# A change to a kernel

A Trainium2 kernel in raw Bass. Each change is traced through the code before it is run; then its result is given, and at the end why.

## The inputs

The reference program's inputs, by name, type and shape:

~~~text
L0_attn_hidden_states: float32 [2, 4096, 256]
L0_attn_W_in: float32 [256, 1288]
L0_attn_conv_w: float32 [768, 4]
L0_attn_conv_b: float32 [768]
L0_attn_dt_bias: float32 [8]
L0_attn_A_log: float32 [8]
L0_attn_D: float32 [8]
L0_attn_rms_w: float32 [512]
L0_attn_W_out: float32 [512, 256]
L0_attn_ln_g: float32 [256]
L0_attn_ln_b: float32 [256]
L0_ffn_weight: float32 [256, 256]
L0_ffn_aux_weight1: float32 [256, 256]
L0_ffn_aux_weight2: float32 [256, 256]
L0_ffn_bias: float32 [256]
~~~

## The kernel

This version passes the check below. Parts that the changes do not touch are left out, as marked.

~~~python
from contextlib import ExitStack
import numpy as np
import concourse.bass as bass
from concourse import mybir
F32 = mybir.dt.float32
F32R = mybir.dt.float32r
ALU = mybir.AluOpType
ACT = mybir.ActivationFunctionType
P = 128
D = 256
DI = 512
H = 8
HD = DI // H
NS = 128
CONV = DI + 2 * NS
TAPS = 4
KD = D // P
KI = DI // P
CT = CONV // P
NG = CT // 2
Q = 2
HALO = TAPS - 1
EPS = 1e-5
BIG = -1e30
BUF = 3
FB = D + H
# ... lines 27 to 33 stand in the diff
    fit = np.polynomial.Chebyshev.fit(w, 2 * np.arctanh(s) / s, LOG_TERMS - 1, domain=[0, 1 / 9])
    return [float(c) for c in fit.convert(kind=np.polynomial.Polynomial).coef]
def program(nc, x, w_in, conv_w, conv_b, dt_bias, a_log, d_skip, rms_w, w_out, ln_g, ln_b,
            f1t, f2t, f3, f_bias, out):
    steps = x.shape[1] // P
    x_t = x.rearrange("q t d -> t q d")
    out_t = out.rearrange("q t d -> t q d")
    logc = log1p_coefficients()
    with ExitStack() as ctx:
        def sb(name, shape, dt=F32):
            return ctx.enter_context(nc.sbuf_tensor(name, shape, dt))
        def sem(name):
            return ctx.enter_context(nc.semaphore(name))
        def sems(name, n):
            return [sem(f"{name}{i}") for i in range(n)]
        ring0, ring1, e_bank0, e_bank1, xt_bank, bg_bank, yoff_bank, yd_bank = [
            ctx.enter_context(nc.psum_tensor(n, [P, 512], F32))
            for n in ("ring0", "ring1", "e_bank0", "e_bank1", "xt_bank", "bg_bank", "yoff_bank", "yd_bank")]
# ... lines 52 to 66 left out
        brow = sb("brow", [LO + 1, FB])
        bias_r = sb("bias_r", [LO + 1, FB], F32R)
        ones_r = sb("ones_r", [LO + 1, P], F32R)
        wo = sb("wo", [P, KI, D])
# ... lines 71 to 77 stand in the diff
        ident = sb("ident", [P, P])
# ... lines 79 to 81 left out
        after = sb("after", [P, P])
# ... lines 83 to 86 left out
        xn = sb("xn", [P, BUF, Q, D])
        raw = sb("raw", [P, BUF, CT, Q, HALO + P])
# ... lines 89 to 91 left out
        dts = sb("dts", [P, BUF, Q * H])
        exs = sb("exs", [P, BUF, 3 * Q * H])
        obuf = sb("obuf", [P, BUF, Q, D])
# ... lines 95 to 97 left out
        ft = sb("ft", [P, Q, D])
        st1 = sb("st1", [P, Q, 6])
        mv1 = sb("mv1", [P, Q, 2])
# ... lines 101 to 111 stand in the diff
        pb = sb("pb", [P, Q * H])
        a48 = sb("a48", [P, LO + Q * H])
# ... lines 114 to 129 left out
        rr = sb("rr", [P, Q])
        yts = sb("yts", [P, Q, KI, P])
        hh = sb("hh", [P, Q, D])
# ... lines 133 to 141 left out
        s_f23 = sem("s_f23")
        s_f23s = sem("s_f23s")
        s_f123 = sem("s_f123")
        s_an = sem("s_an")
        s_apart = sem("s_apart")
        x_loaded = sems("x_loaded", BUF)
        stored = sems("stored", BUF)
        st1_done, mv1_done, ve1_done, rs1_done, xn_done = map(sem, ("st1_done", "mv1_done", "ve1_done", "rs1_done", "xn_done"))
# ... lines 150 to 158 stand in the diff
         o_in_psum, h_done, st2_done, mv2_done, ve2_done, rs2_done, hn_done, hg_done, out_done) = (
            sems(n, Q) for n in (
                "xt2_in_psum", "xsb_done", "xdt_done", "xw_done", "xd_done", "sdec_done", "bg_in_psum", "bg_read",
                "yoff_in_psum", "t1_done", "t2_done", "st_in_psum", "state_done", "yd_in_psum", "y_done", "yg_done",
                "ss_done", "sse_done", "rr_done", "yt_in_psum", "yts_done", "o_in_psum", "h_done", "st2_done",
                "mv2_done", "ve2_done", "rs2_done", "hn_done", "hg_done", "out_done"))
        e_in_psum, e_done, m_done = ([sems(f"{n}{q}_", 2) for q in range(Q)] for n in ("e_in_psum", "e_done", "m_done"))
        def after_step(eng, event, step):
            if isinstance(step, int) and step < 0:
                return
# ... lines 169 to 183 stand in the diff
            return ap.unsqueeze(2).to_broadcast([P, H, HD])
        def count16(k, b):
            if isinstance(k, int):
                return 16 * (k // BUF + 1)
            return (k - b) // BUF * 16 + 16
# ... lines 189 to 194 stand in the diff
                load(j, j, slice(j * P, (j + 1) * P))
            loads = [
                (win[:, :, :], w_in.rearrange("(k p) n -> p k n", p=P)),
                (f1s[:, :, :], f1t.rearrange("(k p) n -> p k n", p=P)),
                (f2s[:, :, :], f2t.rearrange("(k p) n -> p k n", p=P)),
# ... lines 200 to 206 stand in the diff
                sp.dma_start(dst, src).then_inc(s_load, 16)
            sp.wait_ge(s_gp, 1)
# ... lines 209 to 236 stand in the diff
            g.memset(brow[:, :], 0.0).then_inc(s_gp, 1)
# ... lines 238 to 242 left out
            g.memset(a48[:, :], 0.0).then_inc(s_gp, 1)
# ... lines 244 to 261 left out
            def layer_norm_scale(k):
                after_step(pool, mv1_done, k)
                apart(pool)
                g.tensor_scalar(ve1[:, :], mv1[:, :, 1], EPS, 1.0, ALU.add, ALU.mult).then_inc(ve1_done, 1)
                after_step(pool, ve1_done, k)
                g.tensor_tensor(rs1[:, :], ve1[:, :], nhalf[:, :], ALU.pow).then_inc(rs1_done, 1)
            def halo(k, b):
                for c in range(NG):
                    after_step(pool, raw_done[c], k - 1)
                pb_ = (b - 1) % BUF
# ... lines 272 to 315 stand in the diff
                g.tensor_tensor(res[:, b], res[:, b], lnb[:, :].unsqueeze(1).to_broadcast([P, Q, D]), ALU.add)\
                    .then_inc(res_done, 1)
# ... lines 318 to 333 stand in the diff
                after_step(pool, t1_done[q], k)
                after_step(pool, xd_done[q], k)
                g.tensor_tensor(t2[:, q], t1[:, q], xd[:, q], ALU.add).then_inc(t2_done[q], 1)
            def rms_scale(k, q):
                after_step(pool, ss_done[q], k)
                apart(pool)
                g.tensor_scalar(sse[:, q:q + 1], ss[:, q:q + 1], 1.0 / DI, EPS, ALU.mult, ALU.add).then_inc(sse_done[q], 1)
                after_step(pool, sse_done[q], k)
                g.tensor_tensor(rr[:, q:q + 1], sse[:, q:q + 1], nhalf[:, 0:1], ALU.pow).then_inc(rr_done[q], 1)
            def last_norm_scale(k, q):
                after_step(pool, mv2_done[q], k)
                apart(pool)
                g.tensor_scalar(ve2[:, q:q + 1], mv2[:, q, 1:2], EPS, 1.0, ALU.add, ALU.mult).then_inc(ve2_done[q], 1)
                after_step(pool, ve2_done[q], k)
# ... lines 348 to 387 stand in the diff
            v = nc.vector
            dve.wait_ge(s_load, 16 * n_loads)
            dve.wait_ge(s_an, 1)
            v.tensor_scalar(a_neg[:, :], a_neg[:, :], -1.0, None, ALU.mult).then_inc(s_split, 1)
            parts = [(win[:, :, 0:DI], ZC, DI, 0.5), (win[:, :, DI:DI + CONV], CC, CONV, 1.0),
                     (win[:, :, DI + CONV:DI + CONV + H], FC + D, H, 1.0)]
            for src, at, n, scale in parts:
                v.tensor_scalar(wh[:, :, at:at + n], src, scale, None, ALU.mult).then_inc(s_dv, 1)
# ... lines 396 to 417 left out
            for m, bank in enumerate((ring0, ring1)):
                dve.wait_ge(s_dv, 5 + m)
                last = v.tensor_tensor(wl[:, m, FC:FC + D], bank[:, 0:D], wh[:, m, FC:FC + D].bitcast(F32), ALU.subtract)
            last.then_inc(s_split, 1)
            dve.wait_ge(s_split, 2)
            def norm_stats(k, b):
                dve.wait_ge(x_loaded[b], count16(k, b))
# ... lines 425 to 430 stand in the diff
                    last = v.bn_aggr(mv1[:, q], st1[:, q])
                last.then_inc(mv1_done, 1)
            def norm_apply(k, b):
                after_step(dve, rs1_done, k)
                for q in range(Q):
                    last = v.tensor_scalar(xn[:, b, q], xin[:, b, q], mv1[:, q, 0:1], rs1[:, q:q + 1],
                                           ALU.subtract, ALU.mult)
                last.then_inc(xn_done, 1)
            def low_part(k):
                after_step(dve, xh_done, k)
# ... lines 441 to 462 stand in the diff
                v.scalar_tensor_tensor(out=xs[:, b, part].rearrange("p c q t -> p (c q t)"),
                                       in0=xs[:, b, part].rearrange("p c q t -> p (c q t)"), scalar=1.0,
                                       in1=u[:, part].rearrange("p c q t -> p (c q t)"),
                                       op0=ALU.add, op1=ALU.mult).then_inc(xs_done[c], 1)
            def gates(k, b, q):
                after_step(dve, zt_done[q], k)
# ... lines 469 to 477 stand in the diff
                                rows[LO:LO + Q * H, :].bitcast(F32), ALU.subtract).then_inc(rows_done, 1)
            def x_times_dt(k, b, q):
                after_step(dve, xsb_done[q], k)
                v.tensor_tensor(heads(xdt[:, q]), heads(xsb[:, q]), per_head(dts[:, b, q * H:(q + 1) * H]), ALU.mult)\
                    .then_inc(xdt_done[q], 1)
# ... lines 483 to 489 left out
            def scale_off(k, b, q):
                after_step(dve, yoff_in_psum[q], k)
                v.tensor_tensor(heads(t1[:, q]), heads(yoff_bank[:, :]), per_head(exs[:, b, q * H:(q + 1) * H]), ALU.mult)\
                    .then_inc(t1_done[q], 1)
            def new_state(k, q):
                after_step(dve, st_in_psum[q], k)
                after_step(dve, sdec_done[q], k)
                v.tensor_tensor(state[:, q], xt_bank[:, :], sdec[:, q], ALU.add).then_inc(state_done[q], 1)
            def add_diag(k, q):
                after_step(dve, yd_in_psum[q], k)
                after_step(dve, t2_done[q], k)
                v.tensor_tensor(y[:, q], yd_bank[:, :], t2[:, q], ALU.add).then_inc(y_done[q], 1)
            def apply_gate(k, b, q):
                after_step(dve, y_done[q], k)
                v.tensor_tensor(yg[:, q], y[:, q], gate[:, b, q], ALU.mult).then_inc(yg_done[q], 1)
# ... lines 505 to 516 stand in the diff
            def last_apply(k, q):
# ... lines 518 to 574 stand in the diff
            s = nc.scalar
            act.wait_ge(s_load, 16 * n_loads)
            s.activation(a_neg[:, :], a_neg[:, :], ACT.Exp).then_inc(s_an, 1)
            act.wait_ge(s_split, 2)
            def high_part(k):
                after_step(act, xt_in_psum, k)
                s.activation(xh[:, :, :, :].rearrange("p k q t -> p (k q t)"), ring1[:, :], ACT.Copy).then_inc(xh_done, 1)
            def branch(k, q):
                after_step(act, f_in_psum[q], k)
                bank = (ring0, ring1)[q]
                if q == 0:
                    after_step(act, res_chain, k - 1)
                s.activation(ft[:, q], bank[:, 0:D], ACT.Tanh)
                s.activation(v16[:, q], bank[:, D:FB], ACT.Copy).then_inc(f_read[q], 1)
# ... lines 589 to 601 stand in the diff
                after_step(act, z_in_psum[q], k)
                bank = (ring1, ring0)[q]
                s.activation(gate[:, b, q], bank[:, :], ACT.Tanh).then_inc(zt_done[q], 1)
            def sums(k, b):
                after_step(act, sums_in_psum, k)
                s.activation(exs[:, b], bg_bank[:, 0:3 * Q * H], ACT.Exp)
                s.mul(ncs[:, :], bg_bank[:, 0:Q * H], -1.0)
                s.activation(rows[:, :], bg_bank[0:LO + Q * H, 64:64 + P], ACT.Copy).then_inc(sums_read, 1)
            def x_tokens(k, q):
                after_step(act, xt2_in_psum[q], k)
                s.activation(xsb[:, q], xt_bank[:, :], ACT.Copy).then_inc(xsb_done[q], 1)
            def b_and_g(k, q):
                after_step(act, bg_in_psum[q], k)
                s.activation(btg[:, q], bg_bank[:, 0:2 * P], ACT.Copy).then_inc(bg_read[q], 1)
            def decay(k, q, half):
# ... lines 617 to 620 left out
                for j in range(4):
                    h = 4 * half + j
                    last = s.activation(el[:, q, h], e_bank[half][:, j * P:(j + 1) * P], ACT.Exp,
                                        bias=ncs[:, q * H + h:q * H + h + 1])
                last.then_inc(e_done[q][half], 1)
            def square(k, q):
                after_step(act, yg_done[q], k)
                s.activation(junk[:, :], yg[:, q], ACT.Square, accum_out=ss[:, q:q + 1]).then_inc(ss_done[q], 1)
# ... lines 629 to 667 stand in the diff
            mul, tr = nc.tensor.matmul, nc.tensor.transpose
            pe.wait_ge(s_load, 16 * n_loads)
            for m, bank in enumerate((ring0, ring1)):
                for kd in range(KD):
                    last = mul(bank[:, 0:D], f2s[:, kd, m * P:(m + 1) * P], f3s[:, kd], start=kd == 0, stop=kd == KD - 1)
                last.then_inc(s_f23, 1)
            pe.wait_ge(s_f23s, KD)
            for m, bank in enumerate((ring0, ring1)):
                for kd in range(KD):
                    last = mul(bank[:, 0:D], f1s[:, kd, m * P:(m + 1) * P], f23[:, kd], start=kd == 0, stop=kd == KD - 1)
# ... lines 678 to 692 left out
            def conv_project(k, c):
# ... lines 694 to 700 left out
                for i, ct in enumerate((2 * c, 2 * c + 1)):
# ... lines 702 to 706 left out
                    last = split_products(bank[:, i * Q * P:(i + 1) * Q * P], pairs)
                last.then_inc(c_in_psum[c], 1)
            def z_project(k, q):
                after_step(pe, raw_done[1 + q], k)
                cols = slice(ZC, ZC + DI)
                pairs = []
                for kd in range(KD):
                    pairs += [(xh[:, kd, q], wh[:, kd, cols]), (xh[:, kd, q], wl[:, kd, cols]), (xl[:, kd, q], wh[:, kd, cols])]
# ... lines 715 to 721 stand in the diff
                pairs = []
                for kd in range(KD):
                    pairs += [(xh[:, kd, q], wh[:, kd, cols]), (xh[:, kd, q], wl[:, kd, cols]), (xl[:, kd, q], wh[:, kd, cols])]
                split_products(bank, pairs, first=False).then_inc(f_in_psum[q], 1)
            def sums(k):
# ... lines 727 to 729 left out
                mul(bg_bank[:, 0:n], upto[:, :], a48[:, 0:n], start=True, stop=True)
                mul(bg_bank[:, n:2 * n], after[:, :], a48[:, 0:n], start=True, stop=True)
                mul(bg_bank[:, 2 * n:3 * n], ones[:, :], a48[:, 0:n], start=True, stop=True)
# ... lines 733 to 739 stand in the diff
            def b_and_g(k, b, q):
# ... lines 741 to 747 left out
            def exponents(k, q, half):
# ... lines 749 to 751 left out
                bank = e_bank[half]
                mul(bank[:, :], ident_r[:, :], mask_r[:, :], start=True, stop=False)
                for j in range(4):
# ... lines 755 to 765 stand in the diff
            def y_diag(k, q):
                after_step(pe, yts_done[1 - q], k - 1 + q)
                after_step(pe, xdt_done[q], k)
                for h in range(H):
                    if h % 4 == 0:
                        after_step(pe, m_done[q][h // 4], k)
                    last = mul(yd_bank[:, h * HD:(h + 1) * HD], mm[:, q, h], xdt[:, q, h * HD:(h + 1) * HD],
                               start=True, stop=True)
                last.then_inc(yd_in_psum[q], 1)
            def transpose_y(k, q):
                after_step(pe, yg_done[q], k)
# ... lines 777 to 836 stand in the diff
    import concourse.bacc as _bacc
# ... lines 838 to 867 left out
~~~

## The check

Each version is built for the chip and then run in the instruction-level simulator with its race detector on. The run must end, and the outputs must be finite and agree with the reference within bounds. A version can fail by a data race, a semaphore race, a deadlock, NaN or inf, wrong values, a read of memory that it has not written, or a refusal by the build. The simulator fills memory that was never written with NaN and refuses most reads of bytes that still belong to an earlier tile.

## Change 1, to the kernel above

~~~diff
--- before.py
+++ after.py
@@ -27,7 +27,8 @@
 ZC, CC, FC = 0, DI, DI + CONV
 WC = FC + FB
 LO = 32
-LOG_TERMS = 7
+LOG_TERMS = 6
+SOFT_STEPS = LOG_TERMS + 7
 def log1p_coefficients():
     w = (1 - np.cos(np.pi * (np.arange(64) + 0.5) / 64)) / 18
     s = np.sqrt(w)
@@ -71,7 +72,7 @@
         rmsw = sb("rmsw", [P, KI])
         cw = sb("cw", [P, CT, TAPS])
         cb = sb("cb", [P, CT])
-        a_neg = sb("a_neg", [P, H])
+        a_neg = sb("a_neg", [P, Q * H])
         d_bc = sb("d_bc", [P, H])
         lng = sb("lng", [P, D])
         lnb = sb("lnb", [P, D])
@@ -101,11 +102,11 @@
         ve1 = sb("ve1", [P, Q])
         rs1 = sb("rs1", [P, Q])
         v16 = sb("v16", [P, Q, H])
-        m2 = sb("m2", [P, Q * H])
         nab = sb("nab", [P, Q * H])
         ee = sb("ee", [P, Q * H])
         den = sb("den", [P, Q * H])
         rc = sb("rc", [P, Q * H])
+        relu = sb("relu", [P, Q * H])
         sv = sb("sv", [P, Q * H])
         ww = sb("ww", [P, Q * H])
         pa = sb("pa", [P, Q * H])
@@ -150,9 +151,10 @@
         xt_in_psum, xh_done, xl_done = map(sem, ("xt_in_psum", "xh_done", "xl_done"))
         f_in_psum, f_read, z_in_psum, zt_done, gate_done = (sems(n, Q) for n in ("f_in_psum", "f_read", "z_in_psum", "zt_done", "gate_done"))
         c_in_psum, raw_done, th_done, xs_done = (sems(n, NG) for n in ("c_in_psum", "raw_done", "th_done", "xs_done"))
-        tap_done = [sems(f"tap_done{t}_", NG) for t in range(TAPS)]
-        halo_done, m2_done, nab_done, ee_done, den_done, rc_done = map(sem, ("halo_done", "m2_done", "nab_done", "ee_done", "den_done", "rc_done"))
-        log_chain, a_done, res_chain, res_done = map(sem, ("log_chain", "a_done", "res_chain", "res_done"))
+        tap_done = [sems(f"tap_done{t}_", NG) for t in range(HALO)]
+        halo_done, ee_done = map(sem, ("halo_done", "ee_done"))
+        soft = sems("soft", SOFT_STEPS - 1)
+        a_done, res_chain, res_done = map(sem, ("a_done", "res_chain", "res_done"))
         sums_in_psum, sums_read, rows_done, w16_done = map(sem, ("sums_in_psum", "sums_read", "rows_done", "w16_done"))
         (xt2_in_psum, xsb_done, xdt_done, xw_done, xd_done, sdec_done, bg_in_psum, bg_read, yoff_in_psum, t1_done,
          t2_done, st_in_psum, state_done, yd_in_psum, y_done, yg_done, ss_done, sse_done, rr_done, yt_in_psum, yts_done,
@@ -169,15 +171,19 @@
             eng.wait_ge(event, step + 1)
         def apart(eng):
             eng.sem_inc(s_apart, 1)
+        def live(step):
+            return not isinstance(step, int) or 0 <= step < steps
+        def before(k, q):
+            return (k, 0) if q else (k - 1, 1)
+        first, last = BUF, (steps - 2) // BUF * BUF
         def passes(eng, one_pass):
-            for k in range(-2, BUF):
-                one_pass(k, k % BUF, k + 2 < steps, k >= -1, k >= 0)
-            full = (steps - 2) // BUF
-            with eng.Fori(1, full) as i:
+            for k in range(-2, first):
+                one_pass(k, k % BUF)
+            with eng.Fori(first // BUF, last // BUF) as i:
                 for b in range(BUF):
-                    one_pass(i * BUF + b, b, True, True, True)
-            for k in range(full * BUF, steps):
-                one_pass(k, k % BUF, k + 2 < steps, k + 1 < steps, True)
+                    one_pass(i * BUF + b, b)
+            for k in range(last, steps + 1):
+                one_pass(k, k % BUF)
         def heads(ap):
             return ap.rearrange("p (h c) -> p h c", h=H)
         def per_head(ap):
@@ -189,6 +195,8 @@
         block = ctx.enter_context(nc.Block())
         @block.sync
         def _(sp):
+            for b in range(BUF):
+                sp.sem_inc(stored[b], 16)
             def load(step, b, rows_at):
                 sp.dma_start(xin[:, b], x_t[rows_at, :, :]).then_inc(x_loaded[b], 16)
             for j in range(BUF):
@@ -200,7 +208,8 @@
                 (f3s[:, :, :], f3.rearrange("(k p) n -> p k n", p=P)),
                 (wo[:, :, :], w_out.rearrange("(k p) n -> p k n", p=P)),
                 (rmsw[:, :], rms_w), (cw[:, :, :], conv_w.rearrange("(k p) n -> p k n", p=P)), (cb[:, :], conv_b),
-                (a_neg[:, :], a_log.partition_broadcast(P)), (d_bc[:, :], d_skip.partition_broadcast(P)),
+                (a_neg[:, 0:H], a_log.partition_broadcast(P)),
+                (a_neg[:, H:2 * H], a_log.partition_broadcast(P)), (d_bc[:, :], d_skip.partition_broadcast(P)),
                 (lng[:, :], ln_g.partition_broadcast(P)), (lnb[:, :], ln_b.partition_broadcast(P)),
             ]
             for dst, src in loads:
@@ -209,28 +218,29 @@
             for row in (0, LO):
                 sp.dma_start(brow[row:row + 1, 0:D], f_bias.rearrange("(a n) -> a n", a=1)).then_inc(s_load, 16)
                 sp.dma_start(brow[row:row + 1, D:FB], dt_bias.rearrange("(a n) -> a n", a=1)).then_inc(s_load, 16)
-            def one_pass(k, b, has_l, has_f, has_s):
-                if has_f and (not isinstance(k, int) or k + 1 + BUF < steps):
+            def rows_of(step):
+                return slice(step * P, (step + 1) * P) if isinstance(step, int) else bass.ds(step * P, P)
+            def one_pass(k, b, loads_on=True):
+                b1 = (b + 1) % BUF
+                if live(k + 1) and loads_on and live(k + 1 + BUF):
                     after_step(sp, res_done, k + 1)
-                    nb = (b + 1) % BUF
-                    load(k + 4, nb, bass.ds((k + 1 + BUF) * P, P) if not isinstance(k, int)
-                         else slice((k + 1 + BUF) * P, (k + 2 + BUF) * P))
-                if has_s:
-                    after_step(sp, out_done[0], k)
-                    after_step(sp, out_done[1], k)
-                    at = slice(k * P, (k + 1) * P) if isinstance(k, int) else bass.ds(k * P, P)
-                    sp.dma_start(out_t[at, :, :], obuf[:, b]).then_inc(stored[b], 16)
-            for k in range(-2, BUF):
-                one_pass(k, k % BUF, True, k >= -1, k >= 0)
-            full = (steps - 1 - BUF) // BUF
-            with sp.Fori(1, full) as i:
+                    load(k + 1 + BUF, b1, rows_of(k + 1 + BUF))
+                if live(k - 1):
+                    after_step(sp, out_done[0], k - 1)
+                    after_step(sp, out_done[1], k - 1)
+                    bo = (b - 1) % BUF
+                    sp.dma_start(out_t[rows_of(k - 1), :, :], obuf[:, bo]).then_inc(stored[bo], 16)
+            stop = (steps - 1 - BUF) // BUF * BUF
+            for k in range(-2, first):
+                one_pass(k, k % BUF)
+            with sp.Fori(first // BUF, stop // BUF) as i:
                 for b in range(BUF):
-                    one_pass(i * BUF + b, b, True, True, True)
-            for k in range(full * BUF, steps):
-                one_pass(k, k % BUF, k + 2 < steps, k + 1 < steps, True)
+                    one_pass(i * BUF + b, b)
+            for k in range(stop, steps + 1):
+                one_pass(k, k % BUF)
             for b in range(BUF):
-                sp.wait_ge(stored[b], 16 * len(range(b, steps, BUF)))
-        n_loads = 12 + 4
+                sp.wait_ge(stored[b], 16 + 16 * len(range(b, steps, BUF)))
+        n_loads = 13 + 4
         @block.gpsimd
         def _(pool):
             g = nc.gpsimd
@@ -272,44 +282,6 @@
                 if not isinstance(k, int) or k > 0:
                     apart(pool)
                     g.tensor_copy(raw[:, b, :, :, 0:HALO], raw[:, pb_, :, :, P:P + HALO]).then_inc(halo_done, 1)
-            def softplus_in(k):
-                after_step(pool, f_read[0], k)
-                after_step(pool, f_read[1], k)
-                v = v16[:, :, :].rearrange("p q h -> p (q h)")
-                apart(pool)
-                g.tensor_scalar(m2[:, :], v, 0.0, -2.0, ALU.max, ALU.mult).then_inc(m2_done, 1)
-                after_step(pool, m2_done, k)
-                g.tensor_tensor(nab[:, :], v, m2[:, :], ALU.add).then_inc(nab_done, 1)
-            def softplus_den(k):
-                after_step(pool, ee_done, k)
-                apart(pool)
-                g.tensor_scalar(den[:, :], ee[:, :], 2.0, 1.0, ALU.add, ALU.mult).then_inc(den_done, 1)
-            CH = 2 * LOG_TERMS + 2
-            def softplus_out(k, b):
-                after_step(pool, rc_done, k)
-                n = [0]
-                def link(ins):
-                    n[0] += 1
-                    ins.then_inc(log_chain, 1)
-                    pool.wait_ge(log_chain, k * CH + n[0])
-                link(g.tensor_tensor(sv[:, :], ee[:, :], rc[:, :], ALU.mult))
-                link(g.tensor_tensor(ww[:, :], sv[:, :], sv[:, :], ALU.mult))
-                apart(pool)
-                link(g.tensor_scalar(pa[:, :], ww[:, :], logc[-1], logc[-2], ALU.mult, ALU.add))
-                for c in logc[-3::-1]:
-                    link(g.tensor_tensor(pb[:, :], pa[:, :], ww[:, :], ALU.mult))
-                    apart(pool)
-                    link(g.tensor_scalar(pa[:, :], pb[:, :], c, 1.0, ALU.add, ALU.mult))
-                link(g.tensor_tensor(pb[:, :], pa[:, :], sv[:, :], ALU.mult))
-                apart(pool)
-                link(g.tensor_scalar(m2[:, :], m2[:, :], -0.5, 0.0, ALU.mult, ALU.add))
-                link(g.tensor_tensor(dts[:, b], pb[:, :], m2[:, :], ALU.add))
-                assert n[0] == CH
-                d3 = dts[:, b].rearrange("p (q h) -> p q h", q=Q)
-                a3 = a_neg[:, :].unsqueeze(1).to_broadcast([P, Q, H])
-                for at in (0, LO):
-                    ins = g.tensor_tensor(a48[:, at:at + Q * H].rearrange("p (q h) -> p q h", q=Q), d3, a3, ALU.mult)
-                ins.then_inc(a_done, 1)
             def residual(k, b):
                 g.tensor_tensor(res[:, b], xin[:, b], ft[:, :, :], ALU.add).then_inc(res_chain, 1)
                 after_step(pool, res_chain, k)
@@ -318,16 +290,18 @@
             def state_weights(k, b):
                 after_step(pool, sums_read, k)
                 g.tensor_tensor(w16[:, :], dts[:, b], exs[:, b, Q * H:2 * Q * H], ALU.mult).then_inc(w16_done, 1)
-            def scale_x(k, b, q):
+            def scale_x(k, q):
                 after_step(pool, xsb_done[q], k)
                 if q == 0:
                     after_step(pool, w16_done, k)
                 g.tensor_tensor(heads(xw[:, q]), heads(xsb[:, q]), per_head(w16[:, q * H:(q + 1) * H]), ALU.mult)\
                     .then_inc(xw_done[q], 1)
+            def decay_state(k, b, q):
                 after_step(pool, state_done[q], k - 1)
                 g.tensor_tensor(heads(sdec[:, q]), heads(state[:, q]),
                                 per_head(exs[:, b, 2 * Q * H + q * H:2 * Q * H + (q + 1) * H]), ALU.mult)\
                     .then_inc(sdec_done[q], 1)
+            def skip_x(k, q):
                 g.tensor_tensor(heads(xd[:, q]), heads(xsb[:, q]), per_head(d_bc[:, :]), ALU.mult)\
                     .then_inc(xd_done[q], 1)
             def add_skip(k, q):
@@ -348,40 +322,41 @@
                 g.tensor_tensor(rs2[:, q:q + 1], ve2[:, q:q + 1], nhalf[:, 0:1], ALU.pow).then_inc(rs2_done[q], 1)
             def output(k, b, q):
                 after_step(pool, hn_done[q], k)
-                if not isinstance(k, int) or k >= BUF:
-                    if q == 0:
-                        pool.wait_ge(stored[b], count16(k - BUF, b))
+                if q == 0:
+                    pool.wait_ge(stored[b], count16(k, b))
                 g.tensor_tensor(obuf[:, b, q], hh[:, q], lng[:, :], ALU.mult).then_inc(hg_done[q], 1)
                 after_step(pool, hg_done[q], k)
                 g.tensor_tensor(obuf[:, b, q], obuf[:, b, q], res[:, b, q], ALU.add).then_inc(out_done[q], 1)
-            def one_pass(k, b, has_l, has_f, has_s):
-                b1 = (b + 1) % BUF
-                if has_f:
+            def one_pass(k, b):
+                b1, bo = (b + 1) % BUF, (b - 1) % BUF
+                if live(k + 1):
                     halo(k + 1, b1)
-                if has_s:
+                if live(k - 1):
+                    add_skip(k - 1, 1)
+                if live(k):
                     state_weights(k, b)
-                    scale_x(k, b, 0)
-                if has_f:
-                    softplus_in(k + 1)
-                if has_s:
+                    scale_x(k, 0)
+                    decay_state(k, b, 0)
+                if live(k - 1):
+                    rms_scale(k - 1, 1)
+                    last_norm_scale(k - 1, 0)
+                    output(k - 1, bo, 0)
+                if live(k):
+                    skip_x(k, 0)
+                if live(k + 2):
+                    layer_norm_scale(k + 2)
+                if live(k):
                     add_skip(k, 0)
-                if has_l:
-                    layer_norm_scale(k + 2)
-                if has_f:
-                    softplus_den(k + 1)
-                if has_s:
-                    scale_x(k, b, 1)
-                if has_f:
-                    softplus_out(k + 1, b1)
+                    scale_x(k, 1)
+                    decay_state(k, b, 1)
+                    rms_scale(k, 0)
+                if live(k - 1):
+                    last_norm_scale(k - 1, 1)
+                    output(k - 1, bo, 1)
+                if live(k):
+                    skip_x(k, 1)
+                if live(k + 1):
                     residual(k + 1, b1)
-                if has_s:
-                    rms_scale(k, 0)
-                    add_skip(k, 1)
-                    last_norm_scale(k, 0)
-                    rms_scale(k, 1)
-                    output(k, b, 0)
-                    last_norm_scale(k, 1)
-                    output(k, b, 1)
             passes(pool, one_pass)
         @block.vector
         def _(dve):
@@ -425,6 +400,7 @@
                 for q in range(Q):
                     last = v.bn_stats(st1[:, q], xin[:, b, q])
                 last.then_inc(st1_done, 1)
+            def norm_mean_var(k):
                 after_step(dve, st1_done, k)
                 apart(dve)
                 for q in range(Q):
@@ -441,22 +417,17 @@
                 v.tensor_tensor(xl[:, :, :, :].rearrange("p k q t -> p (k q t)"), ring1[:, :],
                                 xh[:, :, :, :].rearrange("p k q t -> p (k q t)").bitcast(F32), ALU.subtract)\
                     .then_inc(xl_done, 1)
-            def tap(k, b, t):
-                for c in range(NG):
-                    if t == 0:
-                        after_step(dve, raw_done[c], k)
-                        if c == 0:
-                            after_step(dve, halo_done, k)
-                    else:
-                        after_step(dve, tap_done[t - 1][c], k)
-                    for ct in (2 * c, 2 * c + 1):
-                        src = raw[:, b, ct, :, t:t + P]
-                        if t == 0:
-                            last = v.tensor_scalar(u[:, ct], src, cw[:, ct, 0:1], cb[:, ct:ct + 1], ALU.mult, ALU.add)
-                        else:
-                            last = v.scalar_tensor_tensor(out=u[:, ct], in0=src, scalar=cw[:, ct, t:t + 1], in1=u[:, ct],
-                                                          op0=ALU.mult, op1=ALU.add)
-                    last.then_inc(tap_done[t][c], 1)
+            def tap(k, b, c, t):
+                if t == 0:
+                    after_step(dve, raw_done[c], k)
+                    if c == 0:
+                        after_step(dve, halo_done, k)
+                else:
+                    after_step(dve, tap_done[t - 1][c], k)
+                for ct in (2 * c, 2 * c + 1):
+                    last = v.scalar_tensor_tensor(out=u[:, ct], in0=raw[:, b, ct, :, t:t + P], scalar=cw[:, ct, t:t + 1],
+                                                  in1=u[:, ct], op0=ALU.mult, op1=ALU.add)
+                last.then_inc(tap_done[t][c], 1)
             def silu(k, b, c):
                 after_step(dve, th_done[c], k)
                 part = slice(2 * c, 2 * c + 2)
@@ -469,9 +440,40 @@
                 bank = (ring1, ring0)[q]
                 v.scalar_tensor_tensor(out=gate[:, b, q], in0=gate[:, b, q], scalar=1.0, in1=bank[:, :],
                                        op0=ALU.add, op1=ALU.mult).then_inc(gate_done[q], 1)
-            def softplus_rec(k):
-                after_step(dve, den_done, k)
-                v.reciprocal(rc[:, :], den[:, :]).then_inc(rc_done, 1)
+            def softplus(k, b, i):
+                vec = v16[:, :, :].rearrange("p q h -> p (q h)")
+                if i == 0:
+                    after_step(dve, f_read[0], k)
+                    after_step(dve, f_read[1], k)
+                    v.tensor_scalar(relu[:, :], vec, 0.0, None, ALU.max)
+                    ins = v.scalar_tensor_tensor(out=nab[:, :], in0=vec, scalar=-1.0, in1=vec, op0=ALU.mult, op1=ALU.min)
+                elif i == 1:
+                    after_step(dve, ee_done, k)
+                    ins = v.tensor_scalar(den[:, :], ee[:, :], 2.0, None, ALU.add)
+                else:
+                    after_step(dve, soft[i - 1], k)
+                    if i == 2:
+                        ins = v.reciprocal(rc[:, :], den[:, :])
+                    elif i == 3:
+                        ins = v.tensor_tensor(sv[:, :], ee[:, :], rc[:, :], ALU.mult)
+                    elif i == 4:
+                        ins = v.tensor_tensor(ww[:, :], sv[:, :], sv[:, :], ALU.mult)
+                    elif i == 5:
+                        ins = v.tensor_scalar(pa[:, :], ww[:, :], logc[-1], None, ALU.mult)
+                    elif i < 4 + LOG_TERMS:
+                        ins = v.scalar_tensor_tensor(out=pa[:, :], in0=pa[:, :], scalar=logc[4 - i], in1=ww[:, :],
+                                                     op0=ALU.add, op1=ALU.mult)
+                    elif i == 4 + LOG_TERMS:
+                        ins = v.scalar_tensor_tensor(out=pb[:, :], in0=pa[:, :], scalar=logc[0], in1=sv[:, :],
+                                                     op0=ALU.add, op1=ALU.mult)
+                    elif i == 5 + LOG_TERMS:
+                        ins = v.tensor_tensor(dts[:, b], pb[:, :], relu[:, :], ALU.add)
+                    else:
+                        for at in (0, LO):
+                            ins = v.tensor_tensor(a48[:, at:at + Q * H], dts[:, b], a_neg[:, :], ALU.mult)
+                        ins.then_inc(a_done, 1)
+                        return
+                ins.then_inc(soft[i], 1)
             def low_rows(k):
                 after_step(dve, sums_read, k)
                 v.tensor_tensor(rows[LO:LO + Q * H, :], bg_bank[LO:LO + Q * H, 64:64 + P],
@@ -505,12 +507,12 @@
             def last_h(k, b, q):
                 after_step(dve, o_in_psum[q], k)
                 after_step(dve, rr_done[q], k)
-                bank = (ring0, ring1)[q]
-                v.scalar_tensor_tensor(out=hh[:, q], in0=bank[:, 0:D], scalar=rr[:, q:q + 1], in1=xn[:, b, q],
+                v.scalar_tensor_tensor(out=hh[:, q], in0=yoff_bank[:, 0:D], scalar=rr[:, q:q + 1], in1=xn[:, b, q],
                                        op0=ALU.mult, op1=ALU.add).then_inc(h_done[q], 1)
             def last_stats(k, q):
                 after_step(dve, h_done[q], k)
                 v.bn_stats(st2[:, q], hh[:, q]).then_inc(st2_done[q], 1)
+            def last_mean_var(k, q):
                 after_step(dve, st2_done[q], k)
                 apart(dve)
                 v.bn_aggr(mv2[:, q], st2[:, q]).then_inc(mv2_done[q], 1)
@@ -518,57 +520,97 @@
                 after_step(dve, rs2_done[q], k)
                 v.tensor_scalar(hh[:, q], hh[:, q], mv2[:, q, 0:1], rs2[:, q:q + 1], ALU.subtract, ALU.mult)\
                     .then_inc(hn_done[q], 1)
-            def one_pass(k, b, has_l, has_f, has_s):
-                b1, b2 = (b + 1) % BUF, (b + 2) % BUF
-                if has_s:
+            def one_pass(k, b):
+                b1, b2, bo = (b + 1) % BUF, (b + 2) % BUF, (b - 1) % BUF
+                if live(k):
                     low_rows(k)
-                if has_l:
+                if live(k - 1):
+                    scale_off(k - 1, bo, 1)
+                if live(k + 2):
                     norm_stats(k + 2, b2)
-                if has_s:
+                if live(k - 1):
+                    add_diag(k - 1, 1)
+                if live(k + 2):
+                    norm_mean_var(k + 2)
+                if live(k):
                     x_times_dt(k, b, 0)
+                if live(k - 1):
+                    apply_gate(k - 1, bo, 1)
+                    last_h(k - 1, bo, 0)
+                    new_state(k - 1, 1)
+                    last_stats(k - 1, 0)
+                if live(k + 1):
+                    softplus(k + 1, b1, 0)
+                if live(k - 1):
+                    last_mean_var(k - 1, 0)
+                if live(k + 1):
+                    tap(k + 1, b1, 0, 0)
+                    softplus(k + 1, b1, 1)
+                if live(k):
                     weigh(k, 0, 0)
+                if live(k + 1):
+                    softplus(k + 1, b1, 2)
+                if live(k):
                     weigh(k, 0, 1)
-                if has_f:
-                    tap(k + 1, b1, 0)
-                if has_s:
+                if live(k + 1):
+                    tap(k + 1, b1, 0, 1)
+                    softplus(k + 1, b1, 3)
+                if live(k - 1):
+                    last_apply(k - 1, 0)
+                if live(k + 1):
+                    softplus(k + 1, b1, 4)
+                    tap(k + 1, b1, 0, 2)
+                    softplus(k + 1, b1, 5)
+                if live(k):
                     scale_off(k, b, 0)
+                if live(k + 1):
+                    softplus(k + 1, b1, 6)
+                    tap(k + 1, b1, 1, 0)
+                    softplus(k + 1, b1, 7)
+                if live(k):
+                    add_diag(k, 0)
+                if live(k + 1):
+                    tap(k + 1, b1, 1, 1)
+                    softplus(k + 1, b1, 8)
+                if live(k):
+                    apply_gate(k, b, 0)
+                if live(k + 1):
+                    tap(k + 1, b1, 1, 2)
+                    softplus(k + 1, b1, 9)
+                if live(k):
+                    x_times_dt(k, b, 1)
+                if live(k - 1):
+                    last_h(k - 1, bo, 1)
+                if live(k + 1):
+                    softplus(k + 1, b1, 10)
+                if live(k):
                     new_state(k, 0)
-                if has_f:
-                    tap(k + 1, b1, 1)
-                if has_l:
+                if live(k - 1):
+                    last_stats(k - 1, 1)
+                if live(k + 1):
+                    softplus(k + 1, b1, 11)
+                    tap(k + 1, b1, 2, 0)
+                    softplus(k + 1, b1, 12)
+                if live(k - 1):
+                    last_mean_var(k - 1, 1)
+                if live(k + 1):
+                    tap(k + 1, b1, 2, 1)
+                    gates(k + 1, b1, 0)
+                    tap(k + 1, b1, 2, 2)
+                    gates(k + 1, b1, 1)
+                if live(k + 2):
                     norm_apply(k + 2, b2)
-                if has_s:
-                    add_diag(k, 0)
-                if has_f:
-                    tap(k + 1, b1, 2)
-                if has_s:
-                    apply_gate(k, b, 0)
-                    x_times_dt(k, b, 1)
+                if live(k):
                     weigh(k, 1, 0)
                     weigh(k, 1, 1)
-                if has_f:
-                    tap(k + 1, b1, 3)
-                    softplus_rec(k + 1)
-                if has_s:
-                    scale_off(k, b, 1)
-                    new_state(k, 1)
-                if has_f:
-                    for c in range(NG):
-                        silu(k + 1, b1, c)
-                    gates(k + 1, b1, 0)
-                    gates(k + 1, b1, 1)
-                if has_s:
-                    add_diag(k, 1)
-                    last_h(k, b, 0)
-                    apply_gate(k, b, 1)
-                    last_stats(k, 0)
-                if has_l:
+                if live(k - 1):
+                    last_apply(k - 1, 1)
+                if live(k + 1):
+                    silu(k + 1, b1, 0)
+                    silu(k + 1, b1, 1)
+                    silu(k + 1, b1, 2)
+                if live(k + 2):
                     low_part(k + 2)
-                if has_s:
-                    last_apply(k, 0)
-                    last_h(k, b, 1)
-                    last_stats(k, 1)
-                    last_apply(k, 1)
             passes(dve, one_pass)
         @block.scalar
         def _(act):
@@ -589,13 +631,17 @@
             def conv_in(k, b, c):
                 after_step(act, c_in_psum[c], k)
                 bank = (ring0, ring1, ring0)[c]
+                after_step(act, xs_done[c], k - 1)
+                for i, ct in enumerate((2 * c, 2 * c + 1)):
+                    s.activation(u[:, ct].rearrange("p q t -> p (q t)"), bank[:, i * Q * P:(i + 1) * Q * P], ACT.Identity,
+                                 bias=cb[:, ct:ct + 1], scale=cw[:, ct, HALO:TAPS])
                 s.activation(raw[:, b, 2 * c:2 * c + 2, :, HALO:], bank[:, :].rearrange("p (c q t) -> p c q t", c=2, q=Q),
                              ACT.Copy).then_inc(raw_done[c], 1)
             def softplus_exp(k):
-                after_step(act, nab_done, k)
+                after_step(act, soft[0], k)
                 s.activation(ee[:, :], nab[:, :], ACT.Exp).then_inc(ee_done, 1)
             def conv_tanh(k, b, c):
-                after_step(act, tap_done[TAPS - 1][c], k)
+                after_step(act, tap_done[HALO - 1][c], k)
                 part = slice(2 * c, 2 * c + 2)
                 s.activation(xs[:, b, part], u[:, part], ACT.Tanh).then_inc(th_done[c], 1)
             def z_tanh(k, b, q):
@@ -629,39 +675,44 @@
             def y_channels(k, q):
                 after_step(act, yt_in_psum[q], k)
                 s.activation(yts[:, q].rearrange("p k t -> p (k t)"), yd_bank[:, :], ACT.Copy).then_inc(yts_done[q], 1)
-            def one_pass(k, b, has_l, has_f, has_s):
+            def one_pass(k, b):
                 b1 = (b + 1) % BUF
-                if has_s:
-                    sums(k, b)
+                if live(k):
                     x_tokens(k, 0)
                     b_and_g(k, 0)
+                if live(k + 1):
+                    branch(k + 1, 0)
+                    branch(k + 1, 1)
+                    conv_in(k + 1, b1, 0)
+                    softplus_exp(k + 1)
+                if live(k):
                     decay(k, 0, 0)
                     decay(k, 0, 1)
-                if has_f:
-                    branch(k + 1, 0)
-                    branch(k + 1, 1)
-                    for c in range(NG):
-                        conv_in(k + 1, b1, c)
-                    softplus_exp(k + 1)
-                if has_s:
+                if live(k - 1):
+                    square(k - 1, 1)
+                    y_channels(k - 1, 1)
+                if live(k + 1):
+                    conv_in(k + 1, b1, 1)
+                    conv_in(k + 1, b1, 2)
+                if live(k):
                     x_tokens(k, 1)
                     b_and_g(k, 1)
+                if live(k + 1):
+                    conv_tanh(k + 1, b1, 0)
+                    z_tanh(k + 1, b1, 0)
+                    z_tanh(k + 1, b1, 1)
+                if live(k):
                     decay(k, 1, 0)
                     decay(k, 1, 1)
-                if has_f:
-                    z_tanh(k + 1, b1, 0)
-                if has_s:
                     square(k, 0)
                     y_channels(k, 0)
-                if has_f:
-                    for c in range(NG):
-                        conv_tanh(k + 1, b1, c)
-                    z_tanh(k + 1, b1, 1)
-                if has_l:
+                if live(k + 1):
+                    conv_tanh(k + 1, b1, 1)
+                    conv_tanh(k + 1, b1, 2)
+                if live(k + 2):
                     high_part(k + 2)
-                if has_s:
-                    square(k, 1)
-                    y_channels(k, 1)
+                if live(k + 1):
+                    sums(k + 1, b1)
             passes(act, one_pass)
         @block.tensor
         def _(pe):
@@ -715,7 +766,8 @@
                 split_products((ring1, ring0)[q][:, :], pairs).then_inc(z_in_psum[q], 1)
             def branch_project(k, q):
                 after_step(pe, xl_done, k)
-                after_step(pe, h_done[q], k - 2)
+                if q == 0:
+                    after_step(pe, gate_done[1], k - 1)
                 bank = (ring0, ring1)[q][:, 0:FB]
                 mul(bank, ones_r[:, :], bias_r[:, :], start=True, stop=False)
                 cols = slice(FC, FC + FB)
@@ -733,7 +785,7 @@
                 mul(bg_bank[0:LO + n, 64:64 + P], a48[:, :], upto[:, :], start=True, stop=True).then_inc(sums_in_psum, 1)
             def x_tokens(k, b, q):
                 after_step(pe, xs_done[NG - 1], k)
-                after_step(pe, state_done[1 - q], k - 1 + q)
+                after_step(pe, state_done[q], k - 1)
                 for ct in range(KI):
                     last = tr(xt_bank[:, ct * P:(ct + 1) * P], xs[:, b, ct, q], ident[:, :])
                 last.then_inc(xt2_in_psum[q], 1)
@@ -755,11 +807,14 @@
                     last = mul(bank[:, j * P:(j + 1) * P], sel_r[:, q * H + 4 * half + j], rows[:, :], start=False, stop=j == 3)
                 last.then_inc(e_in_psum[q][half], 1)
             def y_off(k, b, q):
-                after_step(pe, t1_done[1 - q], k - 1 + q)
+                kp, qp = before(*before(k, q))
+                after_step(pe, h_done[qp], kp)
                 after_step(pe, state_done[q], k - 1)
                 mul(yoff_bank[:, :], xs[:, b, KI + 1, q], state[:, q], start=True, stop=True).then_inc(yoff_in_psum[q], 1)
             def states(k, q):
-                after_step(pe, xsb_done[q], k)
+                kn, qn = (k, 1) if q == 0 else (k + 1, 0)
+                if live(kn):
+                    after_step(pe, xsb_done[qn], kn)
                 after_step(pe, xw_done[q], k)
                 after_step(pe, bg_read[q], k)
                 mul(xt_bank[:, :], btg[:, q, 0:P], xw[:, q], start=True, stop=True).then_inc(st_in_psum[q], 1)
@@ -777,60 +832,56 @@
                 for ki in range(KI):
                     last = tr(yd_bank[:, ki * P:(ki + 1) * P], yg[:, q, ki * P:(ki + 1) * P], ident[:, :])
                 last.then_inc(yt_in_psum[q], 1)
-            def out_project(k, q, has_l, has_f):
+            def out_project(k, q):
                 after_step(pe, yts_done[q], k)
-                if q == 0:
-                    after_step(pe, gate_done[1], k + 1) if has_f else after_step(pe, h_done[0], k - 1)
-                elif has_l:
-                    after_step(pe, xl_done, k + 2)
-                else:
-                    after_step(pe, gate_done[0], k + 1) if has_f else after_step(pe, h_done[1], k - 1)
-                bank = (ring0, ring1)[q]
+                kn, qn = (k, 1) if q == 0 else (k + 1, 0)
+                if live(kn):
+                    after_step(pe, t1_done[qn], kn)
                 for ki in range(KI):
-                    last = mul(bank[:, 0:D], yts[:, q, ki], wo[:, ki], start=ki == 0, stop=ki == KI - 1)
+                    last = mul(yoff_bank[:, 0:D], yts[:, q, ki], wo[:, ki], start=ki == 0, stop=ki == KI - 1)
                 last.then_inc(o_in_psum[q], 1)
-            def one_pass(k, b, has_l, has_f, has_s):
-                b1, b2 = (b + 1) % BUF, (b + 2) % BUF
-                if has_s:
-                    sums(k)
+            def one_pass(k, b):
+                b1, b2, bo = (b + 1) % BUF, (b + 2) % BUF, (b - 1) % BUF
+                if live(k - 1):
+                    y_off(k - 1, bo, 1)
+                    y_diag(k - 1, 1)
+                if live(k):
                     x_tokens(k, b, 0)
-                if has_f:
+                    b_and_g(k, b, 0)
+                if live(k + 1):
                     branch_project(k + 1, 0)
-                if has_s:
-                    b_and_g(k, b, 0)
+                    branch_project(k + 1, 1)
+                    conv_project(k + 1, 0)
+                if live(k - 1):
+                    out_project(k - 1, 0)
+                    states(k - 1, 1)
+                if live(k):
                     exponents(k, 0, 0)
                     exponents(k, 0, 1)
-                if has_f:
-                    branch_project(k + 1, 1)
-                    conv_project(k + 1, 0)
+                if live(k - 1):
+                    transpose_y(k - 1, 1)
+                if live(k + 1):
                     conv_project(k + 1, 1)
-                if has_s:
+                    conv_project(k + 1, 2)
+                if live(k):
                     y_off(k, b, 0)
-                    states(k, 0)
                     y_diag(k, 0)
-                if has_f:
-                    conv_project(k + 1, 2)
-                if has_s:
                     x_tokens(k, b, 1)
                     b_and_g(k, b, 1)
+                if live(k + 1):
+                    z_project(k + 1, 0)
+                    z_project(k + 1, 1)
+                if live(k - 1):
+                    out_project(k - 1, 1)
+                if live(k):
+                    states(k, 0)
                     exponents(k, 1, 0)
                     exponents(k, 1, 1)
-                if has_f:
-                    z_project(k + 1, 0)
-                if has_s:
-                    y_off(k, b, 1)
-                    states(k, 1)
                     transpose_y(k, 0)
-                if has_f:
-                    z_project(k + 1, 1)
-                if has_s:
-                    y_diag(k, 1)
-                    out_project(k, 0, has_l, has_f)
-                if has_l:
+                if live(k + 2):
                     transpose_x(k + 2, b2)
-                if has_s:
-                    transpose_y(k, 1)
-                    out_project(k, 1, has_l, has_f)
+                if live(k + 1):
+                    sums(k + 1)
             passes(pe, one_pass)
 def kernel(**inputs):
     import numpy as _np
~~~

### Trace

1. Hunks in order.
- Constants: LOG_TERMS 6, SOFT_STEPS 13.
- Buffers: `a_neg` becomes [P,16]; `m2` goes and `relu` comes.
- Semaphores: three taps, `soft[0..11]`; the m2, nab, den, rc and log_chain semaphores go.
- Helpers: `live`, `before`, `first`, `last`, and `passes` now runs -2..steps.
- Sync: `stored` pre-incremented by 16, two loads of `a_neg`, stores one pass late, n_loads 17.
- Pool: the softplus functions go; scale_x is split; the order of the pass changes.
- Vector: softplus chain, three taps, `hh` read from `yoff_bank`, new order.
- Scalar: `u` written from the ring, new order, `sums(k+1)` at the end of a pass.
- Tensor: new waits for ring0, `xt_bank` and `yoff_bank`; `out_project` moves to `yoff_bank`.

2. Load count. The list has win, f1s, f2s, f3s, wo, rmsw, cw, cb, two a_neg, d_bc, lng, lnb: 13. The brow rows add 4, so 17 agrees with `n_loads = 13 + 4`.

3. `stored`. Output k waits `count16(k, b)`: 16 for k=0..2, 32 for k=3. The first 16 comes from `sp.sem_inc(stored[b], 16)`, because the first store into slot b needs `out_done`, which itself needs that wait. For k=3 the second 16 is the store of step 0. The tail waits 16 + 16·count, which matches. The Trainium skill asks for a DMA semaphore that is 0 at first DMA use; here it is 16. Whether the builder enforces that cannot be seen, so it stays a small risk.

4. Softplus chain, LOG_TERMS=6. i=5 multiplies by logc[5]. i=6..9 add logc[-2], [-3], [-4], [-5], that is logc[4..1]. i=10 adds logc[0] and multiplies by sv. i=11 adds relu, i=12 writes a48. The increments use soft[0] and soft[2..11], but i=1 also ends in `ins.then_inc(soft[1])`, which i=2 waits on. Nab is min(-v, v) = -|v|. The arithmetic holds. `relu` has no increment of its own, but it is issued before nab on the strict-FIFO Vector queue and read eleven links later.

5. Taps. Scalar writes `u = cw[3]*bank + cb`, with [P,1] pointer operands, legal for an activation. Its increment is on the following copy (`raw_done[c]`), and tap 0 waits `raw_done[c]`. Overwriting `u` waits `xs_done[c]` of k-1, the silu read. The sum over t=0..2 plus tap 3 is complete.

6. What did the removed pool block order? `softplus_in` had `after_step(pool, f_read[0], k)` and `after_step(pool, f_read[1], k)`. The later `residual(k, b)` starts directly with `g.tensor_tensor(res[:, b], xin[:, b], ft[:, :, :], ALU.add)` and has no wait. Its `ft` is written by Scalar in `branch`: `s.activation(ft[:, q], bank[:, 0:D], ACT.Tanh)`. Does something else now cover it?

Middle pass k=3: residual(4) follows rms_scale(3,0), which waits `ss_done[0]` for step 3. Scalar issues square(3,0) after branch(4,0) and branch(4,1) in the same pass, and its queue is strict FIFO, so there is an indirect order. That closes the steady state.

First trip, k=-1: on Pool only `live(0)` and `live(1)` items exist.
- halo(0, 0): its raw_done waits have step -1 and are skipped, and the copy is skipped as k=0.
- state_weights, scale_x, rms_scale and output are all off, since live(-1) and live(-2) are false.
- layer_norm_scale(1): waits `mv1_done` to 2 and `ve1_done` to 2.
- residual(0, 0): reads xin[0] and ft.

So the only relevant wait is `mv1_done`=2. Vector makes it in norm_mean_var(1), near the start of pass -1, before its first wait on f_read (softplus(0, 0) comes after). Vector had waited for `xh_done` of step 0 in low_part(0), but that precedes branch_project(0,·), which itself waits `xl_done`. Hence no path runs from branch(0,0) or branch(0,1) to the Pool read of `ft`.

7. What happens there? After xl_done(0), Tensor performs two branch projections while Scalar follows with tanh into ft. At the same time Vector does two bn_stats, bn_aggr, and Pool two small operations, then reads all of ft. Write and read of ft are unordered on every schedule. If the read wins, ft has never been written.

8. `xt_bank`. Tensor order is x_tokens(k,0), states(k-1,1), x_tokens(k,1), states(k,0). x_tokens(k,q) waits `state_done[q]` of k-1, exactly the preceding states read. states waits `xsb_done` of the next tokens. At the tail states(steps-1,1) skips that wait, but out_project(steps-1,0) before it waited `t1_done[1]`, which Vector issues after new_state(steps-1,0). Covered.

9. `yoff_bank`. Order: y_off(k-1,1), out_project(k-1,0), y_off(k,0), out_project(k-1,1). For y_off(k,0), `before(*before(k, 0))` gives (k-1,0), the h_done of the previous projection. For (k,1) it gives (k-1,1). Out_project(k-1,1) waits `t1_done[0]` of k. Now the tail pass, k=steps: y_off(steps,0) is absent, so out_project(steps-1,1) directly follows out_project(steps-1,0) on the bank, with only `yts_done[1]`. That chain goes back to yg_done[1], and Vector issues `apply_gate(k - 1, bo, 1)` before `last_h(k - 1, bo, 0)`. Nothing on Tensor waits for h_done[0] of the last step, so the Tensor write and the Vector read of `yoff_bank` are unordered too: a second race, which could also be a bank conflict.

10. Ring banks, briefly. ring0 carries branch 0, conv 0, conv 2, z 1; branch waits `gate_done[1]` of k-1. ring1 carries branch 1, conv 1, z 0, transpose; branch waits `xl_done`. Both match the last reader. The waits of conv_project, b_and_g and sums on Tensor are partly left out, and no verdict rests on them.

11. Weighing. The lost f_read wait is met first, in pass -1, and is unordered on every schedule; the tail race on yoff_bank is the second. An unwritten read of ft is a possible face of the first, depending on timing. The expectation is that the race detector reports unordered accesses, most likely on `ft`.

Verdict before the run: it fails with a data race (chance of passing: 4 in 100).

### Result

The version failed with a data race.

~~~text
RaceCondition: Single-core race (core 0)
WRITE(ft) without proper synchronization with prior op READ(ft) which is Pool instruction #25, but this WRITE is only synchronized with Pool instructions through #22.
Prior Instruction I-226 :  PL TensorTensor out=[dt.float32@res_set:[[1536, 128], [1, 512]]] in=[dt.float32@xin_set:[[1536, 128], [1, 512]], dt.float32@ft_set:[[512, 128], [1, 512]]] op=AluOpType.add  update:S[res_chain]++1
Current Instruction I-1890 : ACT Activation wait:S[f_in_psum0]>=1 out=[dt.float32@ft_set:[[512, 128], [1, 256]]] in=[dt.float32@ring0_set:[[512, 128], [1, 256]], 0, 1, 0] func=ActivationFunctionType.Tanh 
~~~

## Why change 1 failed

Another version passed the same check. Against the failing version:

~~~diff
--- before.py
+++ after.py
@@ -283,6 +283,8 @@
                     apart(pool)
                     g.tensor_copy(raw[:, b, :, :, 0:HALO], raw[:, pb_, :, :, P:P + HALO]).then_inc(halo_done, 1)
             def residual(k, b):
+                after_step(pool, f_read[0], k)
+                after_step(pool, f_read[1], k)
                 g.tensor_tensor(res[:, b], xin[:, b], ft[:, :, :], ALU.add).then_inc(res_chain, 1)
                 after_step(pool, res_chain, k)
                 g.tensor_tensor(res[:, b], res[:, b], lnb[:, :].unsqueeze(1).to_broadcast([P, Q, D]), ALU.add)\
@@ -650,6 +652,8 @@
                 s.activation(gate[:, b, q], bank[:, :], ACT.Tanh).then_inc(zt_done[q], 1)
             def sums(k, b):
                 after_step(act, sums_in_psum, k)
+                after_step(act, e_done[1][0], k - 1)
+                after_step(act, e_done[1][1], k - 1)
                 s.activation(exs[:, b], bg_bank[:, 0:3 * Q * H], ACT.Exp)
                 s.mul(ncs[:, :], bg_bank[:, 0:Q * H], -1.0)
                 s.activation(rows[:, :], bg_bank[0:LO + Q * H, 64:64 + P], ACT.Copy).then_inc(sums_read, 1)
@@ -837,6 +841,8 @@
                 kn, qn = (k, 1) if q == 0 else (k + 1, 0)
                 if live(kn):
                     after_step(pe, t1_done[qn], kn)
+                else:
+                    after_step(pe, h_done[1 - q], k)
                 for ki in range(KI):
                     last = mul(yoff_bank[:, 0:D], yts[:, q, ki], wo[:, ki], start=ki == 0, stop=ki == KI - 1)
                 last.then_inc(o_in_psum[q], 1)
~~~

The change removes `softplus_in` from Pool, and with it `after_step(pool, f_read[0], k)` and `after_step(pool, f_read[1], k)`. Those two waits also protected `residual`, which opens with `g.tensor_tensor(res[:, b], xin[:, b], ft[:, :, :], ALU.add)` and waits for nothing itself.

In the pass k=-1, residual(0) on Pool follows only the halo, whose waits and copy are skipped, and `layer_norm_scale(1)`, which waits on `mv1_done` and `ve1_done`. Vector gives `mv1_done` before `softplus(k + 1, b1, 0)`, its first wait on `f_read`. So nothing puts the Pool read I-226 after Scalar's Tanh I-1890 into `ft`. The simulator executed the read first and then found the write synchronized with Pool only through #22, while the read is #25.

Hunk 1 restores both waits directly before the read. That is a cure: `f_read[q]` is incremented by Scalar's Copy into `v16`, issued after the Tanh, and the Trainium skill gives ScalarE a strict FIFO queue. The overwrite in the next pass stays covered by `res_chain`.

A chip could be harmed too. The engines run independently and synchronize only through semaphores, so Pool may add stale bytes of `ft` into `res` (not run).

The trace in hindsight. The forecast was right; steps 6 and 7 decided it, and the message confirms the pair on `ft`. Step 7 is true: the write and the read of `ft` have no order, and the message reports that lack of order. Step 5 overlooks nothing printed. Step 10 says "ring1 carries branch 1, conv 1, z 0, transpose"; that holds. The trace never tested `sums(k + 1)` on Scalar against `decay(k, 1, ·)`; the passing version adds waits on `e_done[1]` there. The second fault of step 9, the tail on `yoff_bank`, is absent from the passing version, which waits `h_done[1 - q]`; the result does not show it. The doubt in step 3 about `stored` starting at 16 is settled for the check only. Some of the waits that step 10 names are left out, as it says.

To carry over. When a block of work moves to another engine, list the waits that went with it and test each remaining reader on the old engine in the first pass, where guarded calls and negative steps remove the indirect orders.
